# A change to a kernel

A Trainium2 kernel in raw Bass. Each change is traced through the code before it is run; then its result is given, and at the end why.

## The inputs

From the reference program:

~~~python
kernel_name = 'mk_gnn_ffn_d1_gnn_r32_7d39a7'
_drawn_inputs = setup_inputs
def setup_inputs(seed: int=0):
    np.random.seed(seed)
    _w = jnp.asarray
    def _rec_inputs():
        import jax
        import jax.numpy as jnp
        _gk = jax.random.key(seed)
        x = -0.0002117 + 1 * jax.random.normal(jax.random.fold_in(_gk, 1), (3125, 256), jnp.float32)
        src = jax.random.randint(jax.random.fold_in(_gk, 2), (50000,), 0, 3125, jnp.int32)
        dst = jax.random.randint(jax.random.fold_in(_gk, 3), (50000,), 0, 3125, jnp.int32)
        _o = jnp.argsort(dst, stable=True)
        src = src[_o]
        dst = dst[_o]
        return (x, src, dst)
    x, src, dst = _rec_inputs()
    def _L0_gnn_setup():
        import jax, jax.numpy as jnp
        import numpy as np
        N_NODES = 3125
        N_EDGES = 100000
        D = 256
        key = jax.random.key(seed)
        ks = jax.random.split(key, 6)
        x = jax.random.normal(ks[0], (N_NODES, D), dtype=jnp.float32)
        edge_src = jax.random.randint(ks[1], (N_EDGES,), 0, N_NODES, dtype=jnp.int32)
        edge_dst = jax.random.randint(ks[2], (N_EDGES,), 0, N_NODES, dtype=jnp.int32)
        w = jnp.ones((1,), dtype=jnp.float32) * 3.0
        W1 = jax.random.normal(ks[3], (64, D), dtype=jnp.float32) * 0.05
        W2 = jax.random.normal(ks[4], (32, 64), dtype=jnp.float32) * 0.1
        W3 = jax.random.normal(ks[5], (D, 32), dtype=jnp.float32) * 0.1
        return {'x': x, 'edge_src': edge_src, 'edge_dst': edge_dst, 'w': w, 'W1': W1, 'W2': W2, 'W3': W3}
    _L0_gnn_all = _L0_gnn_setup()
    _L0_gnn_in = {k: v for k, v in _L0_gnn_all.items() if k in ('w', 'W1', 'W2', 'W3')}
    del _L0_gnn_all
    def _L0_ffn_setup():
        import jax, jax.numpy as jnp
        import numpy as np
        TOP_K = 2
        key = jax.random.key(seed)
        ks = jax.random.split(key, 4)
        B, L, D, H, E = (8, 128, 256, 1024, 8)
        s = 0.02
        return {'x': jax.random.normal(ks[0], (B, L, D), jnp.float32), 'Wg': jax.random.normal(ks[1], (D, E), jnp.float32) * s, 'bg': jnp.zeros((E,), jnp.float32), 'W1': jax.random.normal(ks[2], (E, D, H), jnp.float32) * s, 'b1': jnp.zeros((E, H), jnp.float32), 'W2': jax.random.normal(ks[3], (E, H, D), jnp.float32) * s, 'b2': jnp.zeros((E, D), jnp.float32)}
    _L0_ffn_all = _L0_ffn_setup()
    _L0_ffn_in = {k: v for k, v in _L0_ffn_all.items() if k in ('Wg', 'bg', 'W1', 'b1', 'W2', 'b2')}
    del _L0_ffn_all
    return {'x': x, 'src': src, 'dst': dst, 'L0_gnn_w': _L0_gnn_in['w'], 'L0_gnn_W1': _L0_gnn_in['W1'], 'L0_gnn_W2': _L0_gnn_in['W2'], 'L0_gnn_W3': _L0_gnn_in['W3'], 'L0_ffn_Wg': _L0_ffn_in['Wg'], 'L0_ffn_bg': _L0_ffn_in['bg'], 'L0_ffn_W1': _L0_ffn_in['W1'], 'L0_ffn_b1': _L0_ffn_in['b1'], 'L0_ffn_W2': _L0_ffn_in['W2'], 'L0_ffn_b2': _L0_ffn_in['b2']}
def setup_inputs(seed=0):
    import zlib
    import numpy as np
    out = dict(_drawn_inputs(seed))
    spreads = {'L0_ffn_bg': (0.0, 0.328), 'L0_ffn_b1': (0.0, 0.633), 'L0_ffn_b2': (0.0, 0.1)}
    factors = {}
    for name, (base, spread) in spreads.items():
        noise = np.random.default_rng([zlib.crc32(name.encode()), seed]).standard_normal(out[name].shape)
        drawn = base * np.exp(spread * noise) if base else spread * noise
        out[name] = jnp.asarray(drawn.astype(out[name].dtype))
    for name, factor in factors.items():
        out[name] = (out[name] * factor).astype(out[name].dtype)
    return out
~~~

## The kernel

This version passes the check below. Parts that the changes do not touch are left out, as marked.

~~~python
import math
from contextlib import ExitStack
import concourse.bass as bass
from concourse import mybir
P = 128
NODES, D, EDGES = 3125, 256, 50000
F1, F2 = 64, 32
EXPERTS, HID, TOPK = 8, 1024, 2
TILES = -(-NODES // P)
ROWS = TILES * P
TAIL = NODES - (TILES - 1) * P
GROUP = 5
GROUPS = TILES // GROUP
EDGE_TILES = 392
COLS = (28, 52, 104, 104, 104)
FIRST_TILE = (0, 28, 80, 184, 288)
PAIRS = (52, 76, 128, 128, 128)
FIRST_PAIR = (0, 52, 128, 256, 384, 512)
LOW_HALVES = (4, 6, 11, 11, 32)
SORTS = len(COLS)
Z_SLOTS = 104
Z_SEMS = 16
HOT_RING = 14
PERM_RING = 8
PAIR_LOADS = 4
AHEAD = 0.6
BANK = 512
SLOT_TILES = (TOPK * NODES + EXPERTS * (P - 1)) // P
CHUNK = 1024
CHUNKS = 2 * EXPERTS * D * HID // (P * CHUNK)
HALF = CHUNK // 2
CENTER = NODES // 2
PAD_NODE = ROWS - 1
EPS = 1e-5
Z_SCALE, X_SCALE, W_SCALE, H_SCALE = 2.0**5, 2.0**11, 2.0**8, 2.0**4
PADDED_POSITION = 65536.0
def gnn_moe(nc, x, src, dst, w, w1gT, w2gT, w3gT, wg, bg, weights, b1, b2, out):
    fp32, fp16, i32 = mybir.dt.float32, mybir.dt.float16, mybir.dt.int32
    ALU, ACT, AX = mybir.AluOpType, mybir.ActivationFunctionType, mybir.AxisListType
    z_table = nc.dram_tensor("z_table", (ROWS, P), fp16).ap()
    x_table = nc.dram_tensor("x_table", (ROWS + P, 2 * D), fp16).ap()
    total = nc.dram_tensor("total", (ROWS + P, D), fp32).ap()
    ctx = ExitStack()
    with ctx:
        def sb(name, shape, dt=fp32):
            return ctx.enter_context(nc.sbuf_tensor(name, shape, dt))
        def sem(name):
            return ctx.enter_context(nc.semaphore(name))
        w_hi = sb("w_hi", [P, CHUNKS * 1024], fp16)
# ... lines 50 to 56 left out
        paths = shared[0:1, (Z_SLOTS + HOT_RING + 2) * P // 2:].bitcast(i32).rearrange("o (w h i) -> o w h i", w=2, h=2)
        agg_sb = shared[:, 0:ROWS]
        b1_rep = shared[:, :]
        xs = sb("xs", [P, TILES, D])
        z32 = sb("z32", [P, TILES, F1])
        stage = sb("stage", [P, 2, HALF])
        lanes = sb("lanes", [P, 512])
        src_i = sb("src_i", [P, EDGE_TILES], i32)
        dst_i = sb("dst_i", [P, EDGE_TILES], i32)
        spare = w_lo[:, (CHUNKS - 16) * 1024:].bitcast(fp32)
        xn = spare[:, 0:GROUP * D].rearrange("p (j d) -> p j d", j=GROUP)
        xnT = [spare[:, n * GROUP * D:(n + 1) * GROUP * D].rearrange("p (j d) -> p j d", j=GROUP) for n in (1, 2)]
        z_tab = spare[:, 3 * GROUP * D:3 * GROUP * D + TILES * F1].bitcast(fp16).rearrange(
            "p (i c) -> p i c", i=TILES)
        free = [3 * GROUP * D + TILES * F1]
        def sort_part(n):
            a = free[0]
            free[0] += n
            return spare[:, a:a + n]
        def sort_tiles(cols):
            blocks, pairs = TILES, cols + TILES - 1
            at = dict(
                is_block=sort_part(blocks * cols // 2).bitcast(fp16),
                running=sort_part(blocks * cols // 2 + 1).bitcast(fp16),
                place=sort_part(blocks * cols // 2).bitcast(mybir.dt.int16),
                low=sort_part(PERM_RING * P // 2).bitcast(fp16).rearrange("p (r n) -> p r n", r=PERM_RING),
                high=sort_part(PERM_RING * (cols + pairs) // 2).bitcast(fp16).rearrange("p (r n) -> p r n", r=PERM_RING),
                past=sort_part(pairs // 2).bitcast(fp16))
            for name in ("block_i", "place_i", "tile_i"):
                at[name] = sort_part(cols).bitcast(i32)
            for name in ("block", "base", "in_block", "to", "low_f", "tile_f", "pair_f"):
                at[name] = sort_part(cols)
            return at
        sorts = [sort_tiles(COLS[0])]
        free[0] = 0
        sorts.append(sort_tiles(COLS[1]))
        free[0] = 0
        sorts += [sort_tiles(COLS[2])] * (SORTS - 2)
        assert free[0] <= spare.shape[1]
        hid1T = shared[:, ROWS:ROWS + GROUP * P]
        x_tab = shared[:, 0:TILES * D].bitcast(fp16).rearrange("p (i c) -> p i c", i=TILES)
        xn2T = [a.rearrange("p (j d) -> p j d", j=GROUP)
                for a in (shared[:, TILES * D:(TILES + GROUP) * D],
                          z32[:, :, :].rearrange("p i f -> p (i f)")[:, 0:GROUP * D])]
        hid2T = stage[:, :, :].rearrange("p s n -> p (s n)")[:, 0:GROUP * P // 2].bitcast(fp16)
        h3_sb = [shared[:, ROWS + GROUP * P + n * GROUP * D:ROWS + GROUP * P + (n + 1) * GROUP * D] for n in range(2)]
# ... lines 103 to 121 left out
        iota1 = sb("iota1", [P, P], fp16)
# ... lines 123 to 128 left out
        nmr = sb("nmr", [P, TILES])
        rstd1 = sb("rstd1", [P, TILES])
        xs_flat = xs[:, :, :].rearrange("p i d -> p (i d)")
        TE = TILES * EXPERTS
        used = [0]
        def part(n):
            a = used[0]
            used[0] += n
            return xs_flat[:, a:a + n]
        def te(ap):
            return ap.rearrange("p (i e) -> p i e", e=EXPERTS)
# ... lines 140 to 154 left out
        SLOT_COLS = 5
# ... lines 156 to 168 left out
        before = rows_flat[:, P:2 * P]
# ... lines 170 to 184 left out
        ps = ctx.enter_context(nc.psum_tensor("ps", [P, 8 * BANK], fp32))
# ... lines 186 to 200 left out
        ps_hT = ps[:, 2 * BANK:2 * BANK + HID]
        ps_xT = ps[:, 4 * BANK:4 * BANK + D].bitcast(fp16)
        ps_y = ps[:, 5 * BANK:5 * BANK + D]
        S = {n: sem(n) for n in (
            "table_loaded w3_hi_ok w3_ok h2_hi h3_sb_ok z_now_ok const2 rstd1_ok zero_rows params_in edges_in consts zeros const_chain stats aggr std_ok rstd_ok nmr_ok xn_ok "
            "xs_ok xnT_ps xnT_sb z_ps z32_ok z_hi z_lo z_stored wident_ok "
            "sort_chain scan_ok ranks_ps past_ok paths_ps paths_ok perm_in perm_done sorted_ok lanes_ok "
            "hot_ok pair_done agg_ps w_hi_ok w_lo_ok agg_copied u_ps h1_ok h2_ps h2_ok h3_ps x1_ok "
            "stats2 aggr2 std2_ok rstd2_ok nmr2_ok xn2_ok xn2T_ps xn2T_sb gates_ps x_hi x_lo "
            "x_stored chain exp_in exp_ok counts_in counts_ps lo_hot_ok values_ok hot_hi_ok slot_cols slots_ps "
            "tables_ok biases_in biases2_in tok_gathered tok_ps tok_sb hid_ps hb_ok gelu_ok hT_ps hT_hi_ok "
            "hT_lo_ok y_ps y_a_ok y_ok y_scattered tok_idx dest_idx out_stored"
        ).split()}
        held = {e.engine: sem(f"held{n}") for n, e in enumerate((nc.gpsimd, nc.vector))}
        z_in = [sem(f"z_in{j}") for j in range(Z_SEMS)]
        w_in = [sem(f"w_in{s}") for s in range(2)]
# ... lines 217 to 225 left out
        PARAMS = 10
        def zeros_wide(n):
            return zero16[:, 0:1].broadcast_to([P, n])
        def bcast(ap, n):
            return ap.rearrange("p (o k) -> p o k", o=1).broadcast_to([P, n, ap.shape[1]])
        def bcast_in(ap, n):
            return ap.rearrange("p (k o) -> p k o", o=1).broadcast_to([P, ap.shape[1], n])
        def peeled(eng, n):
            yield 0
            with eng.Fori(1, n) as i:
                yield i
        def freed(eng, name, n):
            if not (isinstance(n, int) and n <= 0):
                eng.wait_ge(S[name], n)
        def hold(eng):
            eng.sem_inc(held[eng.engine], 1)
        def share(i, of, n, ahead=1.0):
            upto = lambda k: min(n, math.ceil(n * k / (of * ahead)))
            return range(upto(i), upto(i + 1))
        block = ctx.enter_context(nc.Block())
# ... lines 246 to 296 left out
        def _(pool):
# ... lines 298 to 306 left out
            def select(ap, op, fill, base, pattern, mult):
                pool.affine_select(out=ap, in_=ap, compare_op=op, fill=fill, base=base,
                                   pattern=pattern, channel_multiplier=mult).then_inc(S["const_chain"], 1)
# ... lines 310 to 328 left out
            ):
                pool.iota(ap, pattern=pattern, base=base, channel_multiplier=mult, **imprecise).then_inc(S["const_chain"], 1)
            pool.wait_ge(S["const_chain"], 24)
            pool.memset(dest_slot[:, :], 0).then_inc(S["consts"], 1)
            pool.wait_ge(S["z_stored"], 16 * GROUPS)
            for c in range(SORTS):
                pool.wait_ge(S["sorted_ok"], c + 1)
                for t in range(COLS[c]):
                    n = FIRST_TILE[c] + t
                    if c > 0 and t % 8 == 0:
                        pool.wait_ge(S["pair_done"], FIRST_PAIR[c - 1] + min(t + 8 + TILES - 1, PAIRS[c - 1]))
                    if n >= Z_SEMS:
                        pool.wait_ge(z_in[n % Z_SEMS], 16 * (n // Z_SEMS))
                    pool.indirect_dma_start(
                        out=z_ring[:, t * P:(t + 1) * P], out_offset=None, in_=z_table,
                        in_offset=bass.IndirectOffsetOnAxis(ap=dst_i[:, n:n + 1], axis=0)).then_inc(z_in[n % Z_SEMS], 16)
            pool.wait_ge(S["w_lo_ok"], 2 * CHUNKS)
            for g in peeled(pool, GROUPS):
                freed(pool, "u_ps", g)
                pool.tensor_copy(z_now[:, :, :], z32[:, bass.ds(g * GROUP, GROUP), :]).then_inc(S["z_now_ok"], 1)
            pool.wait_ge(S["agg_ps"], 1)
            pool.memset(ones, 1.0).then_inc(S["const2"], 1)
            pool.memset(before, 1.0).then_inc(S["const2"], 1)
            pool.iota(lo_iota, pattern=[[1, P]], base=0, channel_multiplier=0, **imprecise).then_inc(S["const2"], 1)
            pool.wait_ge(S["const2"], 2)
            pool.affine_select(out=before, in_=before, compare_op=ALU.is_gt, fill=0.0, base=0,
# ... lines 355 to 367 left out
            def gather(t):
                pool.tensor_copy(tok_slot[:, :], slot_row[:, bass.ds(t, 1)]).then_inc(S["tok_idx"], 1)
                pool.wait_ge(S["tok_idx"], t + 1)
                hold(pool)
                pool.indirect_dma_start(
                    out=x_rows, out_offset=None, in_=x_table,
                    in_offset=bass.IndirectOffsetOnAxis(ap=tok_slot[:, 0:1], axis=0)).then_inc(S["tok_gathered"], 16)
            def scatter(t):
                freed(pool, "y_scattered", 16 * t)
                pool.tensor_copy(dest_slot[:, :], slot_row[:, bass.ds(t, 1)]).then_inc(S["dest_idx"], 1)
                pool.wait_ge(S["dest_idx"], t + 1)
                pool.wait_ge(S["y_ok"], t + 1)
                hold(pool)
                pool.indirect_dma_start(
                    out=total, out_offset=bass.IndirectOffsetOnAxis(ap=dest_slot[:, 0:1], axis=0),
                    in_=y_b, in_offset=None, compute_op=ALU.add).then_inc(S["y_scattered"], 16)
# ... lines 384 to 394 left out
        def _(dve):
# ... lines 396 to 399 left out
            def stats(g, names):
                n_stats, n_aggr = names
                for i in range(g * GROUP, (g + 1) * GROUP):
                    dve.bn_stats(bn[:, i, :], xs[:, i, :]).then_inc(S[n_stats], 1)
                dve.wait_ge(S[n_stats], (g + 1) * GROUP)
                for i in range(g * GROUP, (g + 1) * GROUP):
                    dve.bn_aggr(mv[:, i, :], bn[:, i, :]).then_inc(S[n_aggr], 1)
            def scales(batches, b, n_std, n_rstd, n_nmr):
                part = batches[b]
                dve.wait_ge(S[n_std], b + 1)
                dve.reciprocal(rstd[:, part], std[:, part]).then_inc(S[n_rstd], 1)
                dve.wait_ge(S[n_rstd], b + 1)
                dve.scalar_tensor_tensor(nmr[:, part], mv[:, part, 0], -1.0, rstd[:, part],
                                         ALU.mult, ALU.mult).then_inc(S[n_nmr], 1)
                dve.wait_ge(S[n_nmr], b + 1)
            def normalize(g):
                for j in range(GROUP):
                    i = bass.ds(g * GROUP + j, 1)
                    freed(dve, "xnT_ps", GROUP * g + (j + 1 - GROUP))
                    dve.tensor_scalar(xn[:, j, :], xs[:, i, :].rearrange("p i d -> p (i d)"),
                                      rstd[:, i], nmr[:, i], ALU.mult, ALU.add).then_inc(S["xn_ok"], 1)
            def x_stats(g):
                dve.wait_ge(x_in[g], 32 if g == GROUPS - 1 else 16)
                stats(g, ("stats", "aggr"))
            def z_halves(g):
                group = slice(g * GROUP, (g + 1) * GROUP)
                dve.wait_ge(S["z_ps"], g + 1)
                pz = ps_z[g % 2].rearrange("p (j f) -> p j f", f=F1)
                dve.tensor_scalar(z32[:, group, :], pz, Z_SCALE, None, ALU.mult).then_inc(S["z32_ok"], 1)
                dve.tensor_scalar(z_tab[:, group, 0:F1], pz, Z_SCALE, None, ALU.mult).then_inc(S["z_hi"], 1)
                dve.wait_ge(S["z32_ok"], g + 1)
                dve.wait_ge(S["z_hi"], g + 1)
                dve.tensor_tensor(z_tab[:, group, F1:P], z32[:, group, :], z_tab[:, group, 0:F1],
                                  ALU.subtract).then_inc(S["z_lo"], 1)
            chained = [0]
            def sort_step(ins):
                chained[0] += 1
                ins.then_inc(S["sort_chain"], 1)
                dve.wait_ge(S["sort_chain"], chained[0])
            def rank(c):
                at, cols, pairs = sorts[c], COLS[c], PAIRS[c]
                of = slice(FIRST_TILE[c], FIRST_TILE[c] + cols)
                is_block = at["is_block"].rearrange("p (k i) -> p k i", k=TILES)
                place = at["place"].rearrange("p (k i) -> p k i", k=TILES)
                running = at["running"][:, 1:1 + TILES * cols]
                sort_step(dve.tensor_scalar(at["block_i"], src_i[:, of], 7, None, ALU.logical_shift_right))
                sort_step(dve.tensor_copy(at["block"], at["block_i"]))
                sort_step(dve.tensor_tensor(is_block, bcast(at["block"], TILES),
                                            bcast_in(hi_iota[:, 0:TILES], cols), ALU.is_equal))
                dve.memset(at["running"][:, 0:1], 0.0)
                dve.tensor_tensor_scan(running, at["is_block"], at["is_block"], 0.0, ALU.add, ALU.max).then_inc(S["scan_ok"], 1)
                dve.tensor_scalar(at["to"], dst_i[:, of], float(-CENTER), None, ALU.add).then_inc(S["lanes_ok"], 1)
                sort_step(dve.tensor_scalar(at["base"], at["block"], float(-P), 1.0, ALU.mult, ALU.add))
                sort_step(dve.tensor_tensor(at["in_block"], at["base"], src_i[:, of], ALU.add))
                dve.wait_ge(S["scan_ok"], c + 1)
                dve.wait_ge(S["ranks_ps"], c + 1)
                sort_step(dve.tensor_tensor(place, running.rearrange("p (k i) -> p k i", k=TILES),
                                            bcast_in(ps_rank, cols), ALU.add))
                part = lambda n: ends[0:TILES, n:n + 1]
                sort_step(dve.tensor_scalar(part(0).bitcast(i32), ps_ends, float(P - 1), None, ALU.add))
                sort_step(dve.tensor_tensor(place, place, is_block, ALU.mult))
                sort_step(dve.tensor_scalar(part(1).bitcast(i32), part(0).bitcast(i32), 7, None, ALU.logical_shift_right))
                sort_step(dve.tensor_tensor(place[:, 0:12], place[:, 0:12], place[:, 12:24], ALU.add))
                sort_step(dve.tensor_scalar(part(2), part(1).bitcast(i32), 1.0, block_less1[0:TILES, :], ALU.max, ALU.add))
                sort_step(dve.tensor_tensor(place[:, 0:6], place[:, 0:6], place[:, 6:12], ALU.add))
                dve.tensor_scalar(at["past"][0:TILES, 0:pairs], iota0[0:TILES, 0:pairs], part(2), None,
                                  ALU.is_gt).then_inc(S["past_ok"], 1)
                sort_step(dve.tensor_tensor(place[:, 0:3], place[:, 0:3], place[:, 3:6], ALU.add))
                sort_step(dve.tensor_tensor(place[:, 0], place[:, 0], place[:, 1], ALU.add))
                sort_step(dve.tensor_tensor(place[:, 2], place[:, 2], place[:, 24], ALU.add))
                sort_step(dve.tensor_tensor(place[:, 0], place[:, 0], place[:, 2], ALU.add))
                sort_step(dve.tensor_scalar(at["place_i"], place[:, 0], float(P - 1), None, ALU.add))
                sort_step(dve.tensor_scalar(at["tile_i"], at["place_i"], 7, None, ALU.logical_shift_right))
                sort_step(dve.scalar_tensor_tensor(at["low_f"], at["tile_i"], float(-P), at["place_i"], ALU.mult, ALU.add))
                sort_step(dve.tensor_copy(at["tile_f"], at["tile_i"]))
                sort_step(dve.tensor_tensor(at["pair_f"], at["tile_f"], at["block"], ALU.add))
                dve.wait_ge(S["lanes_ok"], 2 * c + 1)
                dve.wait_ge(S["paths_ps"], c + 1)
                if c > 1:
                    dve.wait_ge(S["pair_done"], FIRST_PAIR[c - 1])
                path = ps_path[:, 0:pairs]
                dve.tensor_scalar(paths[:, 0, c % 2, 0:pairs], path, float(P), None, ALU.mult).then_inc(S["paths_ok"], 1)
                dve.scalar_tensor_tensor(paths[:, 1, c % 2, 0:pairs], path, float(-P), iota128[0:1, 0:pairs],
                                         ALU.mult, ALU.add).then_inc(S["paths_ok"], 1)
            def permute(c, j):
                at, cols = sorts[c], COLS[c]
                n, slot, one = FIRST_TILE[c] + j, j % PERM_RING, slice(j, j + 1)
                if j >= PERM_RING:
                    dve.wait_ge(S["perm_done"], n + 1 - PERM_RING)
                high = at["high"][:, slot]
                dve.tensor_scalar(at["low"][:, slot], iota0[:, :], at["low_f"][:, one], None, ALU.is_equal)
                dve.tensor_scalar(high[:, 0:cols], iota1[:, 0:cols], at["tile_f"][:, one], at["to"][:, one],
                                  ALU.is_equal, ALU.mult)
                dve.tensor_scalar(high[:, cols:], iota1[:, 0:PAIRS[c]], at["pair_f"][:, one], at["in_block"][:, one],
                                  ALU.is_equal, ALU.mult).then_inc(S["perm_in"], 1)
            def sorted_out(c):
                cols, n = COLS[c], FIRST_TILE[c]
                dve.wait_ge(S["perm_done"], n + cols)
                dve.tensor_scalar(dst_i[:, n:n + cols], ps_perm[:, 0:cols], float(CENTER), None,
                                  ALU.add).then_inc(S["sorted_ok"], 1)
                dve.tensor_copy(lanes[:, FIRST_PAIR[c]:FIRST_PAIR[c + 1]],
                                ps_perm[:, cols:cols + PAIRS[c]]).then_inc(S["lanes_ok"], 1)
            def one_hot(c, i):
                n = FIRST_PAIR[c] + i
                if n >= HOT_RING:
                    dve.wait_ge(S["pair_done"], n + 1 - HOT_RING)
                dve.tensor_scalar(hot[:, n % HOT_RING, :], iota1[:, :], lanes[:, n:n + 1], None,
                                  ALU.is_equal).then_inc(S["hot_ok"], 1)
            def low_weights(n):
                at = slice(n * HALF, (n + 1) * HALF)
                dve.wait_ge(S["w_hi_ok"], n + 1)
                dve.scalar_tensor_tensor(w_lo[:, at], stage[:, n % 2, :], W_SCALE, w_hi[:, at],
                                         ALU.mult, ALU.subtract).then_inc(S["w_lo_ok"], 1)
# ... lines 513 to 521 left out
            scales(BATCHES_1, 1, "std_ok", "rstd_ok", "nmr_ok")
            normalize(3)
            z_halves(1)
            normalize(4)
            dve.wait_ge(S["edges_in"], 32)
            dve.wait_ge(S["consts"], 1)
            rank(0)
            z_halves(2)
            for j in range(PERM_RING):
                permute(0, j)
            z_halves(3)
            z_halves(4)
            for j in range(PERM_RING, COLS[0]):
                permute(0, j)
            sorted_out(0)
            dve.tensor_scalar(rstd1[:, :], rstd[:, :], 1.0, None, ALU.add).then_inc(S["rstd1_ok"], 1)
            dve.wait_ge(S["params_in"], 16 * PARAMS)
            dve.tensor_scalar(w_ident[:, :], ident[:, :], w_rep[:, 0:1], None, ALU.mult).then_inc(S["wident_ok"], 1)
            dve.tensor_scalar(w3_parts[:, :], w3g[:, :], W_SCALE, None, ALU.mult).then_inc(S["w3_hi_ok"], 1)
            dve.wait_ge(S["w3_hi_ok"], 1)
            low = slice(2 * F2, 3 * F2)
# ... lines 543 to 546 left out
            for c in range(SORTS):
                if c + 1 < SORTS:
                    rank(c + 1)
                dve.wait_ge(S["lanes_ok"], 2 * c + 2)
                for i in range(PAIRS[c]):
                    if c + 1 < SORTS:
                        for j in share(i, PAIRS[c], COLS[c + 1], AHEAD):
                            permute(c + 1, j)
                            if j == COLS[c + 1] - 1:
                                sorted_out(c + 1)
                    one_hot(c, i)
                    for n in share(i, PAIRS[c], LOW_HALVES[c]):
                        low_weights(low_done + n)
                low_done += LOW_HALVES[c]
            half = 3 * BANK
            dve.wait_ge(S["agg_ps"], 1)
            dve.tensor_copy(agg_sb[:, half:ROWS], ps_agg[:, half:ROWS]).then_inc(S["agg_copied"], 1)
            def low_h2(g):
                low = slice(F2, 2 * F2)
                dve.wait_ge(S["h2_hi"], g + 1)
                dve.scalar_tensor_tensor(hid2T[low, :], ps_h2[low, :], 0.0, hid2T[low, :],
                                         ALU.max, ALU.subtract).then_inc(S["h2_ok"], 1)
            def x1_rows(g):
                rows = xs[:, g * GROUP:(g + 1) * GROUP, :].rearrange("p j d -> p (j d)")
                dve.wait_ge(S["h3_sb_ok"], g + 1)
                dve.tensor_tensor(rows, h3_sb[g % 2], rows, ALU.add).then_inc(S["x1_ok"], 1)
                dve.wait_ge(S["x1_ok"], g + 1)
                stats(g, ("stats2", "aggr2"))
            def x_low(g):
                group = slice(g * GROUP, (g + 1) * GROUP)
                dve.wait_ge(S["x_hi"], g + 1)
                dve.scalar_tensor_tensor(x_tab[:, group, D:2 * D], xs[:, group, :], X_SCALE, x_tab[:, group, 0:D],
                                         ALU.mult, ALU.subtract).then_inc(S["x_lo"], 1)
            def normalize_x1(g):
                dve.wait_ge(x1_stored[g], 16)
                for i in range(g * GROUP, (g + 1) * GROUP):
                    dve.tensor_scalar(xs[:, i, :], xs[:, i, :], rstd[:, i:i + 1], nmr[:, i:i + 1],
                                      ALU.mult, ALU.add).then_inc(S["xn2_ok"], 1)
# ... lines 585 to 599 left out
            def step(ins):
                chain[0] += 1
                ins.then_inc(S["chain"], 1)
                dve.wait_ge(S["chain"], chain[0])
# ... lines 604 to 608 left out
            def first_of(values, v, idx, mask):
                step(dve.tensor_reduce(v, te(values), AX.X, ALU.max))
                step(dve.tensor_tensor(te(eq), te(values), bcast_in(v, EXPERTS), ALU.is_equal))
                step(dve.scalar_tensor_tensor(te(cand), te(eq), -float(EXPERTS), e_b, ALU.mult, ALU.add))
                step(dve.tensor_reduce(idx, te(cand), AX.X, ALU.min))
                step(dve.tensor_tensor(te(mask), te(cand), bcast_in(idx, EXPERTS), ALU.is_equal))
# ... lines 615 to 669 left out
            def copy_xT(t):
                dve.wait_ge(S["tok_ps"], t + 1)
                dve.tensor_copy(xT, ps_xT).then_inc(S["tok_sb"], 1)
            def add_b1(t):
                ex_t = dve.value_load(tile_expert[0:1, bass.ds(t, 1)], min_val=0, max_val=EXPERTS - 1)
                dve.wait_ge(S["hid_ps"], t + 1)
                dve.scalar_tensor_tensor(hb, ps_hid, 1.0 / (X_SCALE * W_SCALE), b1_rep[:, bass.ds(ex_t * HID, HID)],
                                         ALU.mult, ALU.add).then_inc(S["hb_ok"], 1)
            def low_half(t):
                dve.wait_ge(S["hT_hi_ok"], t + 1)
                dve.scalar_tensor_tensor(hT_lo, ps_hT, H_SCALE, hT_hi, ALU.mult, ALU.subtract).then_inc(S["hT_lo_ok"], 1)
            def add_b2(t):
                ex_t = dve.value_load(tile_expert[0:1, bass.ds(t, 1)], min_val=0, max_val=EXPERTS - 1)
                dve.wait_ge(S["y_ps"], t + 1)
                freed(dve, "y_ok", t)
                dve.scalar_tensor_tensor(y_a, ps_y, 1.0 / (H_SCALE * W_SCALE), b2_rep[:, bass.ds(ex_t * D, D)],
                                         ALU.mult, ALU.add).then_inc(S["y_a_ok"], 1)
# ... lines 687 to 703 left out
        def _(act):
# ... lines 705 to 707 left out
            def load_table(function):
                act.activation(unread[:, :], eps_t[:, :], function).then_inc(S["table_loaded"], 1)
            def deviations(part, n_aggr, n_std):
                act.wait_ge(S[n_aggr], part.stop)
                act.activation(std[:, part], mv[:, part, 1], ACT.Sqrt, bias=eps_t[:, 0:1]).then_inc(S[n_std], 1)
            load_table(ACT.Sqrt)
            deviations(BATCHES_1[0], "aggr", "std_ok")
            def copy_transposed(g, target, names, buffers=1):
                n_ps, n_sb, n_free = names
                freed(act, n_free, g + 1 - buffers)
                for j in range(GROUP):
                    act.wait_ge(S[n_ps], GROUP * g + (j + 1))
                    act.activation(target[:, j, :], ps_t[j], ACT.Copy).then_inc(S[n_sb], 1)
            for g in range(GROUPS):
                copy_transposed(g, xnT[g % 2], ("xnT_ps", "xnT_sb", "z_ps"), 2)
                if g == 2:
                    deviations(BATCHES_1[1], "aggr", "std_ok")
            act.wait_ge(S["rstd1_ok"], 1)
            with act.Fori(0, CHUNKS) as i:
                for s in range(2):
                    act.wait_ge(w_in[s], 16 * i + 16)
                    act.activation(w_hi[:, bass.ds(i * CHUNK + s * HALF, HALF)], stage[:, s, :], ACT.Copy,
                                   scale=W_SCALE).then_inc(S["w_hi_ok"], 1)
            with act.Fori(0, TILES) as i:
                at = bass.ds(i, 1)
                row = xs[:, at, :].rearrange("p i d -> p (i d)")
                act.activation(row, row, ACT.Identity, bias=nmr[:, at], scale=rstd1[:, at]).then_inc(S["xs_ok"], 1)
            half = 3 * BANK
            act.wait_ge(S["agg_ps"], 1)
            act.activation(agg_sb[:, 0:half], ps_agg[:, 0:half], ACT.Copy).then_inc(S["agg_copied"], 1)
            act.wait_ge(S["w_lo_ok"], 2 * CHUNKS)
            def h3_rows(g):
                act.wait_ge(S["h3_ps"], g + 1)
                freed(act, "x1_ok", g - 1)
                act.activation(h3_sb[g % 2], ps_h3, ACT.Relu, scale=1.0 / (H_SCALE * W_SCALE)).then_inc(S["h3_sb_ok"], 1)
            for g in range(GROUPS):
                act.wait_ge(S["u_ps"], g + 1)
                freed(act, "h2_ps", g)
                act.activation(hid1T[0:F1, :], ps_u, ACT.Relu, scale=H_SCALE / Z_SCALE).then_inc(S["h1_ok"], 1)
                act.wait_ge(S["h2_ps"], g + 1)
                freed(act, "h3_ps", g)
# ... lines 749 to 763 left out
            def gelu(t):
                act.wait_ge(S["hb_ok"], t + 1)
                freed(act, "hT_ps", t)
                act.activation(hid32, hb, ACT.Gelu).then_inc(S["gelu_ok"], 1)
            def high_half(t):
                act.wait_ge(S["hT_ps"], t + 1)
                act.activation(hT_hi, ps_hT, ACT.Copy, scale=H_SCALE).then_inc(S["hT_hi_ok"], 1)
            def weigh(t):
                act.wait_ge(S["y_a_ok"], t + 1)
                freed(act, "y_scattered", 16 * t)
                act.activation(y_b, y_a, ACT.Copy, scale=slot_gate[:, bass.ds(t, 1)]).then_inc(S["y_ok"], 1)
# ... lines 775 to 783 left out
        def _(pe):
            def keep_busy(n):
                with pe.Fori(0, n) as _i:
                    pe.matmul(ps_idle, zero16[:, 0:P], zeros_wide(BANK), start=True, stop=True)
# ... lines 788 to 790 left out
            def transposes(g, rows, names, banks=range(GROUP)):
                n_rows, n_ps, n_sb = names
                for j in banks:
                    pe.wait_ge(S[n_rows], GROUP * g + (j + 1))
                    freed(pe, n_sb, GROUP * g + (j + 1 - GROUP))
                    for c in range(2):
                        last = pe.transpose(ps_t[j][:, c * P:(c + 1) * P], rows[:, j, c * P:(c + 1) * P], ident[:, :])
                    last.then_inc(S[n_ps], 1)
            def z_product(g):
                freed(pe, "z_lo", g - 1)
                for j in range(GROUP):
                    pe.wait_ge(S["xnT_sb"], GROUP * g + (j + 1))
                    for c in range(2):
                        last = pe.matmul(ps_z[g % 2][:, j * F1:(j + 1) * F1], xnT[g % 2][:, j, c * P:(c + 1) * P],
                                         w1g[:, c, :], start=c == 0, stop=c == 1)
                last.then_inc(S["z_ps"], 1)
            def ranks(c):
                cols = COLS[c]
                running = sorts[c]["running"]
                upto = running[:, cols:cols + 1 + (TILES - 1) * cols:cols]
                above = running[:, 0:1 + (TILES - 1) * cols:cols]
                pe.wait_ge(S["scan_ok"], c + 1)
                pe.matmul(ps_ends, upto, ones16[:, 0:1], start=True, stop=True)
                pe.matmul(ps_rank, after16[:, :], above, start=True, stop=False)
                pe.matmul(ps_rank, before16[:, :], upto, start=False, stop=True).then_inc(S["ranks_ps"], 1)
                pe.wait_ge(S["past_ok"], c + 1)
                pe.matmul(ps_path[:, 0:PAIRS[c]], ones16[0:TILES, 0:1], sorts[c]["past"][0:TILES, 0:PAIRS[c]],
                          start=True, stop=True).then_inc(S["paths_ps"], 1)
            def permute(c, j):
                at, cols = sorts[c], COLS[c]
                pe.wait_ge(S["perm_in"], FIRST_TILE[c] + j + 1)
                if j == 0:
                    pe.wait_ge(S["paths_ok"], 2 * c + 2)
                pe.matmul(ps_perm[:, 0:cols + PAIRS[c]], at["low"][:, j % PERM_RING], at["high"][:, j % PERM_RING],
                          start=j == 0, stop=j == cols - 1).then_inc(S["perm_done"], 1)
            def pair_values(c, i, which, most):
                at = paths[:, which, c % 2, i:i + PAIR_LOADS]
                return nc.values_load_multi_w_load_instructions(
                    at, engines=(mybir.EngineType.PE,), min_val=0, max_val=most * P,
                    skip_runtime_bounds_check_because="a tile of the ring, or a block of nodes")[1]
            def pair(c, i, block, tile):
                n = FIRST_PAIR[c] + i
                if i < COLS[c]:
                    t = FIRST_TILE[c] + i
                    pe.wait_ge(z_in[t % Z_SEMS], 16 * (t // Z_SEMS) + 16)
                pe.wait_ge(S["hot_ok"], n + 1)
                pe.matmul(ps_agg[:, bass.ds(block, P)], z_ring[:, bass.ds(tile, P)], hot[:, n % HOT_RING, :],
                          start=False, stop=False, skip_group_check=True).then_inc(S["pair_done"], 1)
            transposes(0, xn, ("xn_ok", "xnT_ps", "xnT_sb"))
            pe.wait_ge(S["params_in"], 16 * PARAMS)
            for g in range(GROUPS - 1):
                transposes(g + 1, xn, ("xn_ok", "xnT_ps", "xnT_sb"))
                if g == GROUPS - 2:
                    ranks(0)
                z_product(g)
            z_product(GROUPS - 1)
            for j in range(COLS[0]):
                permute(0, j)
            banks = [(a, min(a + BANK, ROWS)) for a in range(0, ROWS, BANK)]
            pe.wait_ge(S["z_lo"], GROUPS)
            for a, b in banks:
                pe.matmul(ps_agg[:, a:b], zero16[:, 0:P], zeros_wide(b - a), start=True, stop=False,
                          skip_group_check=True)
            for c in range(SORTS):
                if c + 1 < SORTS:
                    ranks(c + 1)
                pe.wait_ge(S["paths_ok"], 2 * c + 2)
                for i in range(PAIRS[c]):
                    if c + 1 < SORTS:
                        for j in share(i, PAIRS[c], COLS[c + 1], AHEAD):
                            permute(c + 1, j)
                    if i % PAIR_LOADS == 0:
                        blocks = pair_values(c, i, 0, TILES - 1)
# ... lines 864 to 872 left out
            def fold_halves(g):
                freed(pe, "h1_ok", g)
                pe.wait_ge(S["z_now_ok"], g + 1)
                for j in range(GROUP):
                    pe.matmul(ps_u[:, j * P:(j + 1) * P], fold[:, :], agg_sb[:, bass.ds(g * GROUP * P + j * P, P)],
                              start=True, stop=False)
                    last = pe.matmul(ps_u[:, j * P:(j + 1) * P], z_now[:, j, :], w_ident[:, :], start=False, stop=True)
                last.then_inc(S["u_ps"], 1)
            def middle(g):
                pe.wait_ge(S["h1_ok"], g + 1)
                freed(pe, "h2_ok", g)
                pe.matmul(ps_h2[:, 0:BANK], w2g[:, :], hid1T[0:F1, 0:BANK], start=True, stop=True)
                pe.matmul(ps_h2[:, BANK:], w2g[:, :], hid1T[0:F1, BANK:], start=True, stop=True).then_inc(S["h2_ps"], 1)
            def widen(g):
                pe.wait_ge(S["h2_ok"], g + 1)
                freed(pe, "h3_sb_ok", g)
                for j in range(GROUP):
                    last = pe.matmul(ps_h3[:, j * D:(j + 1) * D], hid2T[0:3 * F2, j * P:(j + 1) * P], w3_parts[:, :],
                                     start=True, stop=True)
                last.then_inc(S["h3_ps"], 1)
# ... lines 893 to 901 left out
            def gates(g):
                for j in range(GROUP):
                    at = (g * GROUP + j) * EXPERTS
                    pe.wait_ge(S["xn2T_sb"], GROUP * g + (j + 1))
                    for c in range(2):
                        last = pe.matmul(ps_gate[:, at:at + EXPERTS], xn2T[g % 2][:, j, c * P:(c + 1) * P], wgate[:, c, :],
                                         start=c == 0, stop=c == 1)
                last.then_inc(S["gates_ps"], 1)
# ... lines 910 to 935 left out
            def transpose_tokens(t):
                pe.wait_ge(S["tok_gathered"], 16 * t + 16)
                freed(pe, "tok_sb", t)
                for c in range(4):
                    last = pe.transpose(ps_xT[:, c * P:(c + 1) * P], x_rows[:, c * P:(c + 1) * P], ident16[:, :])
                last.then_inc(S["tok_ps"], 1)
            def first_product(t):
                base = pe.value_load(tile_base[0:1, bass.ds(t, 1)], min_val=0, max_val=(EXPERTS - 1) * 2 * HID)
                pe.wait_ge(S["tok_sb"], t + 1)
                freed(pe, "hb_ok", t)
                for half in range(2):
                    o = ps_hid[:, half * BANK:(half + 1) * BANK]
                    for c in range(2):
                        at = bass.ds(base + (c * HID + half * BANK), BANK)
                        pe.matmul(o, xT[:, c * P:(c + 1) * P], w_hi[:, at], start=c == 0, stop=False)
                        pe.matmul(o, xT[:, (2 + c) * P:(3 + c) * P], w_hi[:, at], start=False, stop=False)
                        last = pe.matmul(o, xT[:, c * P:(c + 1) * P], w_lo[:, at], start=False, stop=c == 1)
                last.then_inc(S["hid_ps"], 1)
            def transpose_hidden(t):
                pe.wait_ge(S["gelu_ok"], t + 1)
                freed(pe, "hT_lo_ok", t)
                for m in range(HID // P):
                    last = pe.transpose(ps_hT[:, m * P:(m + 1) * P], hid32[:, m * P:(m + 1) * P], ident[:, :])
                last.then_inc(S["hT_ps"], 1)
            def second_product(t):
                base = pe.value_load(tile_base[0:1, bass.ds(t, 1)], min_val=0, max_val=(EXPERTS - 1) * 2 * HID)
                pe.wait_ge(S["hT_lo_ok"], t + 1)
                freed(pe, "y_a_ok", t)
                n = HID // P
                for m in range(n):
                    at = bass.ds(base + (CHUNKS // 2 * 1024 + m * D), D)
                    pe.matmul(ps_y, hT_hi[:, m * P:(m + 1) * P], w_hi[:, at], start=m == 0, stop=False)
                    pe.matmul(ps_y, hT_lo[:, m * P:(m + 1) * P], w_hi[:, at], start=False, stop=False)
                    last = pe.matmul(ps_y, hT_hi[:, m * P:(m + 1) * P], w_lo[:, at], start=False, stop=m == n - 1)
                last.then_inc(S["y_ps"], 1)
# ... lines 971 to 985 left out
def kernel(**inputs):
# ... lines 987 to 989 left out
    def grab(name):
        return np.ascontiguousarray(np.asarray(inputs[name]))
    def edges(name, fill):
        a = np.full((P * EDGE_TILES,), fill, np.int32)
        a[:EDGES] = grab(name)
        return a.reshape(P, EDGE_TILES)
# ... lines 996 to 1012 left out
    args = [nc.dram_tensor(f"in_{n}", a.shape, mybir.dt.from_np(a.dtype), kind="ExternalInput").ap()
            for n, a in arrays.items()]
    out = nc.dram_tensor("out_0", (NODES, D), mybir.dt.float32, kind="ExternalOutput").ap()
# ... lines 1016 to 1019 left out
~~~

## The check

Each version is built for the chip and then run in the instruction-level simulator with its race detector on. The run must end, and the outputs must be finite and agree with the reference within bounds. A version can fail by a data race, a semaphore race, a deadlock, NaN or inf, wrong values, a read of memory that it has not written, or a refusal by the build. The simulator fills memory that was never written with NaN and refuses most reads of bytes that still belong to an earlier tile.

## Change 1, to the kernel above

~~~diff
--- before.py
+++ after.py
@@ -12,18 +12,21 @@
 GROUP = 5
 GROUPS = TILES // GROUP
 EDGE_TILES = 392
-COLS = (28, 52, 104, 104, 104)
-FIRST_TILE = (0, 28, 80, 184, 288)
-PAIRS = (52, 76, 128, 128, 128)
-FIRST_PAIR = (0, 52, 128, 256, 384, 512)
-LOW_HALVES = (4, 6, 11, 11, 32)
+COLS = (24, 48, 80, 80, 80, 80)
+FIRST_TILE = (0, 24, 72, 152, 232, 312)
+PAIRS = (48, 72, 104, 104, 104, 104)
+FIRST_PAIR = (0, 48, 120, 224, 328, 432, 536)
+HALVES = (3, 6, 12, 12, 12, 19)
 SORTS = len(COLS)
-Z_SLOTS = 104
+Z_SLOTS = 80
 Z_SEMS = 16
-HOT_RING = 14
+HOT_RING = 16
 PERM_RING = 8
+GAP_RING = 4
 PAIR_LOADS = 4
-AHEAD = 0.6
+AHEAD = 0.45
+HALVES_AHEAD = 0.8
+ROWS_WINDOW = 3
 BANK = 512
 SLOT_TILES = (TOPK * NODES + EXPERTS * (P - 1)) // P
 CHUNK = 1024
@@ -60,7 +63,7 @@
         xs = sb("xs", [P, TILES, D])
         z32 = sb("z32", [P, TILES, F1])
         stage = sb("stage", [P, 2, HALF])
-        lanes = sb("lanes", [P, 512])
+        lanes = sb("lanes", [P, FIRST_PAIR[SORTS]])
         src_i = sb("src_i", [P, EDGE_TILES], i32)
         dst_i = sb("dst_i", [P, EDGE_TILES], i32)
         spare = w_lo[:, (CHUNKS - 16) * 1024:].bitcast(fp32)
@@ -78,21 +81,22 @@
             at = dict(
                 is_block=sort_part(blocks * cols // 2).bitcast(fp16),
                 running=sort_part(blocks * cols // 2 + 1).bitcast(fp16),
-                place=sort_part(blocks * cols // 2).bitcast(mybir.dt.int16),
                 low=sort_part(PERM_RING * P // 2).bitcast(fp16).rearrange("p (r n) -> p r n", r=PERM_RING),
                 high=sort_part(PERM_RING * (cols + pairs) // 2).bitcast(fp16).rearrange("p (r n) -> p r n", r=PERM_RING),
+                gap=sort_part(GAP_RING * pairs // 2).bitcast(fp16).rearrange("p (r n) -> p r n", r=GAP_RING),
                 past=sort_part(pairs // 2).bitcast(fp16))
             for name in ("block_i", "place_i", "tile_i"):
                 at[name] = sort_part(cols).bitcast(i32)
-            for name in ("block", "base", "in_block", "to", "low_f", "tile_f", "pair_f"):
+            for name in ("block", "base", "in_block", "to", "low_f", "tile_f", "less_pair"):
                 at[name] = sort_part(cols)
             return at
         sorts = [sort_tiles(COLS[0])]
-        free[0] = 0
+        free[0] = spare.shape[1] - HALVES[-1] * HALF // 2
         sorts.append(sort_tiles(COLS[1]))
-        free[0] = 0
+        free[0] = spare.shape[1] - HALVES[-1] * HALF // 2
         sorts += [sort_tiles(COLS[2])] * (SORTS - 2)
         assert free[0] <= spare.shape[1]
+        assert sum(HALVES) == 2 * CHUNKS
         hid1T = shared[:, ROWS:ROWS + GROUP * P]
         x_tab = shared[:, 0:TILES * D].bitcast(fp16).rearrange("p (i c) -> p i c", i=TILES)
         xn2T = [a.rearrange("p (j d) -> p j d", j=GROUP)
@@ -204,7 +208,7 @@
         S = {n: sem(n) for n in (
             "table_loaded w3_hi_ok w3_ok h2_hi h3_sb_ok z_now_ok const2 rstd1_ok zero_rows params_in edges_in consts zeros const_chain stats aggr std_ok rstd_ok nmr_ok xn_ok "
             "xs_ok xnT_ps xnT_sb z_ps z32_ok z_hi z_lo z_stored wident_ok "
-            "sort_chain scan_ok ranks_ps past_ok paths_ps paths_ok perm_in perm_done sorted_ok lanes_ok "
+            "sort_chain scan_ok ranks_ps past_ok paths_ps paths_ok ranked gap_ok pair_in perm_in perm_done sorted_ok lanes_ok "
             "hot_ok pair_done agg_ps w_hi_ok w_lo_ok agg_copied u_ps h1_ok h2_ps h2_ok h3_ps x1_ok "
             "stats2 aggr2 std2_ok rstd2_ok nmr2_ok xn2_ok xn2T_ps xn2T_sb gates_ps x_hi x_lo "
             "x_stored chain exp_in exp_ok counts_in counts_ps lo_hot_ok values_ok hot_hi_ok slot_cols slots_ps "
@@ -335,7 +339,7 @@
                 pool.wait_ge(S["sorted_ok"], c + 1)
                 for t in range(COLS[c]):
                     n = FIRST_TILE[c] + t
-                    if c > 0 and t % 8 == 0:
+                    if c > 0 and t % 8 == 0 and t < COLS[c - 1]:
                         pool.wait_ge(S["pair_done"], FIRST_PAIR[c - 1] + min(t + 8 + TILES - 1, PAIRS[c - 1]))
                     if n >= Z_SEMS:
                         pool.wait_ge(z_in[n % Z_SEMS], 16 * (n // Z_SEMS))
@@ -440,8 +444,8 @@
                 at, cols, pairs = sorts[c], COLS[c], PAIRS[c]
                 of = slice(FIRST_TILE[c], FIRST_TILE[c] + cols)
                 is_block = at["is_block"].rearrange("p (k i) -> p k i", k=TILES)
-                place = at["place"].rearrange("p (k i) -> p k i", k=TILES)
                 running = at["running"][:, 1:1 + TILES * cols]
+                place = running.bitcast(mybir.dt.int16).rearrange("p (k i) -> p k i", k=TILES)
                 sort_step(dve.tensor_scalar(at["block_i"], src_i[:, of], 7, None, ALU.logical_shift_right))
                 sort_step(dve.tensor_copy(at["block"], at["block_i"]))
                 sort_step(dve.tensor_tensor(is_block, bcast(at["block"], TILES),
@@ -472,7 +476,8 @@
                 sort_step(dve.tensor_scalar(at["tile_i"], at["place_i"], 7, None, ALU.logical_shift_right))
                 sort_step(dve.scalar_tensor_tensor(at["low_f"], at["tile_i"], float(-P), at["place_i"], ALU.mult, ALU.add))
                 sort_step(dve.tensor_copy(at["tile_f"], at["tile_i"]))
-                sort_step(dve.tensor_tensor(at["pair_f"], at["tile_f"], at["block"], ALU.add))
+                dve.scalar_tensor_tensor(at["less_pair"], at["tile_f"], -1.0, at["block"],
+                                         ALU.mult, ALU.subtract).then_inc(S["ranked"], 1)
                 dve.wait_ge(S["lanes_ok"], 2 * c + 1)
                 dve.wait_ge(S["paths_ps"], c + 1)
                 if c > 1:
@@ -489,8 +494,6 @@
                 high = at["high"][:, slot]
                 dve.tensor_scalar(at["low"][:, slot], iota0[:, :], at["low_f"][:, one], None, ALU.is_equal)
                 dve.tensor_scalar(high[:, 0:cols], iota1[:, 0:cols], at["tile_f"][:, one], at["to"][:, one],
-                                  ALU.is_equal, ALU.mult)
-                dve.tensor_scalar(high[:, cols:], iota1[:, 0:PAIRS[c]], at["pair_f"][:, one], at["in_block"][:, one],
                                   ALU.is_equal, ALU.mult).then_inc(S["perm_in"], 1)
             def sorted_out(c):
                 cols, n = COLS[c], FIRST_TILE[c]
@@ -555,9 +558,9 @@
                             if j == COLS[c + 1] - 1:
                                 sorted_out(c + 1)
                     one_hot(c, i)
-                    for n in share(i, PAIRS[c], LOW_HALVES[c]):
+                    for n in share(i, PAIRS[c], HALVES[c], HALVES_AHEAD):
                         low_weights(low_done + n)
-                low_done += LOW_HALVES[c]
+                low_done += HALVES[c]
             half = 3 * BANK
             dve.wait_ge(S["agg_ps"], 1)
             dve.tensor_copy(agg_sb[:, half:ROWS], ps_agg[:, half:ROWS]).then_inc(S["agg_copied"], 1)
@@ -722,16 +725,48 @@
                 copy_transposed(g, xnT[g % 2], ("xnT_ps", "xnT_sb", "z_ps"), 2)
                 if g == 2:
                     deviations(BATCHES_1[1], "aggr", "std_ok")
+            def gap(c, j):
+                at = sorts[c]
+                if j == 0:
+                    act.wait_ge(S["ranked"], c + 1)
+                if j >= GAP_RING:
+                    act.wait_ge(S["pair_in"], FIRST_TILE[c] + j + 1 - GAP_RING)
+                act.activation(at["gap"][:, j % GAP_RING], iota1[:, 0:PAIRS[c]], ACT.Abs,
+                               bias=at["less_pair"][:, j:j + 1]).then_inc(S["gap_ok"], 1)
+            def pair_hot(c, j):
+                at, n = sorts[c], FIRST_TILE[c] + j
+                if j + 1 < COLS[c]:
+                    gap(c, j + 1)
+                act.wait_ge(S["gap_ok"], n + 1)
+                if j >= PERM_RING:
+                    act.wait_ge(S["perm_done"], n + 1 - PERM_RING)
+                act.activation(at["high"][:, j % PERM_RING, COLS[c]:], at["gap"][:, j % GAP_RING], ACT.Relu,
+                               bias=at["in_block"][:, j:j + 1], scale=float(-P)).then_inc(S["pair_in"], 1)
+            def high_weights(n):
+                act.wait_ge(w_in[n % 2], 16 * (n // 2) + 16)
+                act.activation(w_hi[:, n * HALF:(n + 1) * HALF], stage[:, n % 2, :], ACT.Copy,
+                               scale=W_SCALE).then_inc(S["w_hi_ok"], 1)
+            def rows(i):
+                row = xs[:, i, :]
+                act.activation(row, row, ACT.Identity, bias=nmr[:, i:i + 1], scale=rstd1[:, i:i + 1]).then_inc(S["xs_ok"], 1)
+            gap(0, 0)
+            for j in range(COLS[0]):
+                pair_hot(0, j)
             act.wait_ge(S["rstd1_ok"], 1)
-            with act.Fori(0, CHUNKS) as i:
-                for s in range(2):
-                    act.wait_ge(w_in[s], 16 * i + 16)
-                    act.activation(w_hi[:, bass.ds(i * CHUNK + s * HALF, HALF)], stage[:, s, :], ACT.Copy,
-                                   scale=W_SCALE).then_inc(S["w_hi_ok"], 1)
-            with act.Fori(0, TILES) as i:
-                at = bass.ds(i, 1)
-                row = xs[:, at, :].rearrange("p i d -> p (i d)")
-                act.activation(row, row, ACT.Identity, bias=nmr[:, at], scale=rstd1[:, at]).then_inc(S["xs_ok"], 1)
+            high_done = 0
+            for c in range(SORTS):
+                if c + 1 < SORTS:
+                    gap(c + 1, 0)
+                for i in range(PAIRS[c]):
+                    if c + 1 < SORTS:
+                        for j in share(i, PAIRS[c], COLS[c + 1], AHEAD):
+                            pair_hot(c + 1, j)
+                    for n in share(i, PAIRS[c], HALVES[c], HALVES_AHEAD):
+                        high_weights(high_done + n)
+                    if c == ROWS_WINDOW:
+                        for n in share(i, PAIRS[c], TILES):
+                            rows(n)
+                high_done += HALVES[c]
             half = 3 * BANK
             act.wait_ge(S["agg_ps"], 1)
             act.activation(agg_sb[:, 0:half], ps_agg[:, 0:half], ACT.Copy).then_inc(S["agg_copied"], 1)
@@ -813,12 +848,14 @@
                 pe.matmul(ps_ends, upto, ones16[:, 0:1], start=True, stop=True)
                 pe.matmul(ps_rank, after16[:, :], above, start=True, stop=False)
                 pe.matmul(ps_rank, before16[:, :], upto, start=False, stop=True).then_inc(S["ranks_ps"], 1)
+            def path(c):
                 pe.wait_ge(S["past_ok"], c + 1)
                 pe.matmul(ps_path[:, 0:PAIRS[c]], ones16[0:TILES, 0:1], sorts[c]["past"][0:TILES, 0:PAIRS[c]],
                           start=True, stop=True).then_inc(S["paths_ps"], 1)
             def permute(c, j):
                 at, cols = sorts[c], COLS[c]
                 pe.wait_ge(S["perm_in"], FIRST_TILE[c] + j + 1)
+                pe.wait_ge(S["pair_in"], FIRST_TILE[c] + j + 1)
                 if j == 0:
                     pe.wait_ge(S["paths_ok"], 2 * c + 2)
                 pe.matmul(ps_perm[:, 0:cols + PAIRS[c]], at["low"][:, j % PERM_RING], at["high"][:, j % PERM_RING],
@@ -840,10 +877,10 @@
             pe.wait_ge(S["params_in"], 16 * PARAMS)
             for g in range(GROUPS - 1):
                 transposes(g + 1, xn, ("xn_ok", "xnT_ps", "xnT_sb"))
-                if g == GROUPS - 2:
-                    ranks(0)
                 z_product(g)
+            ranks(0)
             z_product(GROUPS - 1)
+            path(0)
             for j in range(COLS[0]):
                 permute(0, j)
             banks = [(a, min(a + BANK, ROWS)) for a in range(0, ROWS, BANK)]
@@ -854,6 +891,7 @@
             for c in range(SORTS):
                 if c + 1 < SORTS:
                     ranks(c + 1)
+                    path(c + 1)
                 pe.wait_ge(S["paths_ok"], 2 * c + 2)
                 for i in range(PAIRS[c]):
                     if c + 1 < SORTS:
~~~

### Trace

1. The hunks, in order.
 - Constants: six sorts, `Z_SLOTS` 80, `HOT_RING` 16, new `GAP_RING`, `HALVES`, `HALVES_AHEAD` and `ROWS_WINDOW`.
 - `lanes` is sized by `FIRST_PAIR[SORTS]`.
 - `sort_tiles`: drops `place`, adds `gap`, renames `pair_f` to `less_pair`; sorts 1 and up start at a new offset in `spare`.
 - Semaphores `ranked`, `gap_ok` and `pair_in` are added.
 - Pool: the `pair_done` wait gains `t < COLS[c - 1]`.
 - `rank`: `place` aliases `running`; `less_pair` increments `ranked`.
 - DVE `permute`: loses the pair half of `high`.
 - The DVE low-weight loop uses `HALVES`.
 - ACT: adds `gap`, `pair_hot`, unrolled `high_weights` and `rows`.
 - PE: `ranks` is split into `ranks` and `path`; `permute` also waits `pair_in`; the start-up order of `ranks(0)`, `z_product` and `path(0)` changes.

2. Constants. `COLS` sums to 24+48+4·80 = 392, which is `EDGE_TILES`. `PAIRS` is `COLS`+24 in each entry, and `FIRST_PAIR` runs 0, 48, 120, 224, 328, 432, 536, so index 6 exists. `CHUNKS` = 2·8·256·1024/(128·1024) = 32, and `HALVES` sums to 3+6+12+12+12+19 = 64 = 2·32. All agree.

3. Space in `spare`: 16·1024 fp16 are 8192 fp32 columns. Sorts 1 and up start at 8192 − 19·512/2 = 3328. For 80 columns the parts are 1000+1001+512+736+208+52+800 = 4309, ending at 7637. Sort 0 starts at 3840+1600 = 5440 and takes 300+301+512+288+96+24+240 = 1761, ending at 7201. Both fit.

4. Sort 1 spans 3328 to 6181 (600+601+512+480+144+36+480 = 2853) and so covers `z_tab` at 3840 to 5440. Is `z_tab` already stored to DRAM when `rank(1)` writes there? Lines 543 to 546, just before the loop, are left out, so this cannot be settled from the print.

5. `place` over `running`: the first write reads `running` and writes the same elements in place, after `dve.wait_ge(S["ranks_ps"], c + 1)`. The increment sits on the last of the three matmuls, and the Trainium skill's TensorE page says that matmuls complete in program order, so PE has finished reading `upto` and `above`. The element size stays 2 bytes, so the alias is exact.

6. ACT arithmetic: `gap` is |iota1 − tile − block|; `pair_hot` gives relu(in_block − 128·gap). With `in_block` in 1 to 128, a gap of 0 leaves `in_block` and a gap of 1 or more gives 0. That equals the removed `is_equal`/`mult`. The ring waits are `pair_in` ≥ n+1−4 for `gap` and `perm_done` ≥ n+1−8 for `high`. The first ACT read of `less_pair` follows `ranked`, which stands after the completed steps that made `in_block`.

7. Pool: for c=1, `COLS[0]` is 24, so slots 24 to 47 are new and need no wait; for c=2, slots 48 to 79 are likewise new. From c=3 on the sizes are equal at 80, so every eighth column waits. That condition drops nothing needed.

8. PE start-up, new order: z_product(0) to z_product(3) with the transposes, then `ranks(0)`, `z_product(GROUPS - 1)`, `path(0)`. DVE order, unchanged: `z_halves(1)`, `normalize(4)`, `rank(0)`, `z_halves(2)`. Can PE reach `ranks(0)`? z_product(3) runs `freed(pe, "z_lo", g - 1)`, a wait for 2. `z_halves(1)` supplies the second count before `rank(0)` begins, given `z_halves(0)` earlier (lines 513 to 521 are left out). ACT's `copy_transposed(3)` needs `z_ps` ≥ 2, also met. PE gets to `ranks(0)`.

9. `rank(0)` on DVE increments `scan_ok`; `ranks(0)` runs and increments `ranks_ps` to 1; DVE continues through `past_ok`, `ranked` and then stands at `dve.wait_ge(S["paths_ps"], c + 1)`, a wait for 1. The `lanes_ok` wait before it asks for 1, and `rank` itself incremented it when writing `to`.

10. Who increments `paths_ps`? Only `path(0)`, which PE now issues after z_product(4). That product begins with `freed(pe, "z_lo", g - 1)` for g=4: `z_lo` ≥ 3. `z_lo` is incremented only in `z_halves`, once per call. The third call is `z_halves(2)`, printed on the line after `rank(0)`. At this point the count is 2.

11. So DVE waits inside `rank(0)` for `paths_ps` ≥ 1, and PE waits inside z_product(4) for `z_lo` ≥ 3, each behind the other. Could an earlier hidden call lift `z_lo` to 3? The groups 1 to 4 are all printed, once each, in order, with only group 0 to come before; `z_halves` for group 2 is after `rank(0)`. In the earlier kernel the path matmul was part of `ranks(0)`, issued before z_product(3), so `paths_ps` came first. The Trainium skill's PSUM page calls the ScalarE, VectorE and GpSimdE queues strict FIFO and lists TensorE's matmuls as starting in program order, so neither engine can step past its wait.

12. ACT cannot break the cycle: it passes the group-4 copies (`z_ps` ≥ 3 is met) and goes into `gap(0, 0)` and `pair_hot`, which touch neither semaphore. It stops at `perm_done` when j reaches 8.

13. Weighing: the `z_tab` question of step 4 is possible and undecided, and comes later, in `rank(1)`. The cycle between `paths_ps` and `z_lo` is met on every schedule, before any sort finishes. The forecast is that DVE and PE stop for ever at the first sort.

Verdict before the run: it deadlocks (chance of passing: 3 in 100).

### Result

The version deadlocked.

~~~text
DeadlockException: Deadlock detected!
simulate(): machine quiescent with 11 timeline(s) still parked — deadlock:
  Core 0: PE waits for DVE, DVE waits for PE.
  The program has branches, so an instruction said to be still to come may never run.
  Core 0: PE is stuck at I-7697 (EventSemaphore, just before kernel.py:839): z_lo (Sem126) is 2 and must be >= 3. DVE I-2162 (TensorTensor, kernel.py:436) would add 1, but comes 5 instructions after I-2155, where DVE is stuck; 2 more instructions would add to it.
  Core 0: DVE is stuck at I-2155 (TensorScalarPtr, kernel.py:486): paths_ps (Sem133) is 0 and must be >= 1. PE I-7713 (Matmult, kernel.py:853) would add 1, but comes 11 instructions after I-7697, where PE is stuck; 5 more instructions would add to it.
  Core 0: ACT is stuck at I-5357 (Activation, kernel.py:743): perm_done (Sem139) is 0 and must be >= 1. PE I-7717 (Matmult, kernel.py:861) would add 1, but comes 13 instructions after I-7697, where PE is stuck; 391 more instructions would add to it.
  Core 0: PL is stuck at I-2
~~~

## Trying a fix

Step 11's cycle: PE's `z_lo` 2 of 3 needs `z_halves(2)`; DVE's `paths_ps` 0 of 1 needs `path(0)`. ACT's `perm_done` follows; PL's line is cut. Swapping DVE's calls keeps the `ranks`/`path` split. Whether step 4's `rank(1)` overlap with `z_tab` lacks a `z_stored` wait cannot be settled from the print.

~~~diff
--- before.py
+++ after.py
@@ -529,6 +529,6 @@
             dve.wait_ge(S["edges_in"], 32)
             dve.wait_ge(S["consts"], 1)
+            z_halves(2)
             rank(0)
-            z_halves(2)
             for j in range(PERM_RING):
                 permute(0, j)
@@ -550,4 +550,6 @@
             for c in range(SORTS):
                 if c + 1 < SORTS:
+                    if c == 0:
+                        dve.wait_ge(S["z_stored"], 16 * GROUPS)
                     rank(c + 1)
                 dve.wait_ge(S["lanes_ok"], 2 * c + 2)
~~~

`z_halves(2)` needs only `z_ps` 3, and z_product(2) needs `z_lo` 1, so the third count arrives before `rank(0)`; PE then reaches `path(0)`. The added wait orders the stores of `z_tab` before `rank(1)` overwrites it, using Pool's count of 16 * GROUPS. It could block only if the unprinted store code depends on a later DVE step. Other hidden faults in the ACT rings remain possible, but their printed waits agree, so passing is more likely than not. Chance of passing: 70 in 100.

The patched version passed the check.

The run confirms that moving `z_halves(2)` ahead of `rank(0)` breaks the cycle and keeps the `ranks`/`path` split; `rank(0)` now stands behind group 2's product. The `z_stored` wait rests on a guess at lines 543 to 546. Its need is not proven. The patched version was not run on a chip.

## Why change 1 failed

Two in-order engines stop when each waits for an increment placed behind the other's wait. The rule comes from the code and the message. Before the change the path matmul sat in `ranks(0)`, ahead of `z_product(3)`, so `rank(0)` was served before PE needed group 2's halves. The Trainium skill's PSUM page gives VectorE strict FIFO and TensorE matmuls program order, so a chip would hang too (not run).

The trace in hindsight. The forecast was right, and steps 8 to 11 decided it. Step 12's stop at `perm_done` matches ACT's place.

Steps 8 and 11 took group 0's call of `z_halves` from left-out lines; the message's `z_lo` of 2 confirms that call. Step 4 stays open: the failing run stopped before `rank(1)`, and the patched version has its own `z_stored` wait there, so its pass does not show whether the left-out lines already ordered the stores of `z_tab`.

To carry over. When an instruction that increments a semaphore is moved later in its engine's order, past a wait, check whether the increment for that wait comes, on another engine or through a chain of engines, after a wait for the moved instruction's own increment.
